# A change to a kernel

A Trainium2 kernel in raw Bass. Each change is traced through the code before it is run; then its result is given, and at the end why.

## The inputs

The reference program's inputs, by name, type and shape:

~~~text
x: float32 [2, 1024, 2048]
ctx_4096: float32 [2, 2048, 2048]
L0_xattn_x1_scale: float32 [1]
L0_xattn_x1_zp: float32 [1]
L0_xattn_x2_scale: float32 [1]
L0_xattn_x2_zp: float32 [1]
L0_ffn_weight_q3: int8 [131072, 12]
L0_ffn_weight_norm: float32 [131072, 1]
L0_ffn_bias: float32 [2048]
~~~

## The kernel

This version passes the check below. Parts that the changes do not touch are left out, as marked.

~~~python
import concourse.bass as bass
from concourse import mybir
from contextlib import ExitStack
P = 128
B, M, D = 2, 1024, 2048
N = 512
NC = D // N
T = D // P
RT = M // P
NT = B * RT
I = 4
G = NT // I
H1 = B * NC * RT // I
GROUP = 32
BYTES = D * 3 // 8
BP = BYTES // P
EPS = 1e-5
RSQRT_SEED = float(0x5F3759DF)
ROUND = 12582912.0
NEWTON = 3
XL = 7 + 3 * NEWTON
COLS = 32
# ... lines 23 to 29 stand in the diff
                                mybir.dt.int16, mybir.dt.uint8)
    ALU = mybir.AluOpType
    ACT = mybir.ActivationFunctionType
    AX = mybir.AxisListType
    x_rows = x.rearrange("b m n -> (b m) n")
    out_rows = out.rearrange("b m n -> (b m) n")
    x1_rows = nc.dram_tensor("x1_scratch", [NT * P, D], fp32, kind="Internal").ap()
    stack = ExitStack()
    with stack:
# ... lines 39 to 44 left out
        def u1T_rows(b, r, half):
            rows_ = W[:, NC - 1 - b].rearrange("p a t n -> p (a t n)")
            if half is None:
                return rows_[:, bass.ds(r * D, D)]
            return rows_[:, bass.ds(r * D + half * (D // 2), D // 2)]
# ... lines 50 to 54 left out
        full = sb("full", [P, D], fp32)
        quant = full[:, :].bitcast(i16)
        ctx_q = quant[:, 0:D]
        x_q = quant[:, D:2 * D]
        rows = sb("rows", [P, 2, D], fp16)
        full_h = full[:, :].bitcast(fp16).rearrange("p (a n) -> p a n", a=2)
        def y_parts(g, i):
            return full_h[:, :] if isinstance(g, int) and g == 0 and i % 2 == 1 else rows[:, :]
        def y_part(g, i, part):
            return y_parts(g, i)[:, part].rearrange("p (t q) -> p t q", t=T)
        def by_slice(row):
            return row.rearrange("p (q t) -> p t q", t=T)
        resid = sb("resid", [P, I, N], fp32)
        misc = sb("misc", [P, D], fp32)
# ... lines 69 to 73 left out
        norms_all = scratch[:, 0:2 * N]
        wtmp = scratch[:, 2 * N:5 * N]
        y_in = [full[:, :], scratch[:, 0:D]]
        wf = wtmp[:, 0:2 * N].rearrange("p (a n) -> p a n", a=2)
        codes = wf.bitcast(i32)
# ... lines 79 to 88 left out
        def raw(c):
            area = scratch[:, 0:2 * N] if c < 2 else spare[:, stage_at[c]:stage_at[c] + 2 * N]
            return (area.bitcast(u8)[:, 0:NC * BYTES].rearrange("p (o k) -> p o k", o=NC),
                    area[:, 3 * D // 8:D // 2].rearrange("p (o k) -> p o k", o=NC))
# ... lines 93 to 107 left out
        inv1, inv2, c1, c2, d1, d2, s12, d1c, s12d2, kd1, amax, gmax, wexp, wscale = (
# ... lines 109 to 126 left out
        normsall_loaded = sem("normsall_loaded")
        ctx_loaded = [sem(f"ctx_loaded{j}") for j in range(4)]
# ... lines 129 to 131 left out
        stored = [sem(f"stored{i}") for i in range(I)]
# ... lines 133 to 143 left out
        amax_ready = sem("amax_ready")
        wscale_link = sem("wscale_link")
        ctx_rounded = sem("ctx_rounded")
        u2_ready = sem("u2_ready")
# ... lines 148 to 158 left out
        x_rounded = sem("x_rounded")
# ... lines 160 to 165 left out
        acc_ready = sem("acc_ready")
        resid_ready = sem("resid_ready")
        tile_done = sem("tile_done")
# ... lines 169 to 180 left out
        word_link = sem("word_link")
        code_link = sem("code_link")
        wf_ready = sem("wf_ready")
        wh_ready = sem("wh_ready")
        wl_ready = sem("wl_ready")
        block = stack.enter_context(nc.Block())
        def tiles_before(h, i):
            return I * h + i + 1
# ... lines 189 to 195 stand in the diff
            def load_y0(i):
                if i == 0:
                    sp.wait_ge(acc_ready, RT * NC)
                    for n in range(I):
                        sp.wait_ge(stored[n], 16 * (RT - 1))
                sp.dma_start(y0_in[:, i], x1_rows[i * P:(i + 1) * P, :]).then_inc(y0_loaded[i], 16)
            def load_x1(g, i):
                y = g * I + i
                if isinstance(g, int) and g == 1 and i < 2:
# ... lines 205 to 208 left out
            def load_weights(c):
                if c == 0:
                    sp.wait_ge(amax_ready, 1)
                elif c == 1:
                    sp.wait_ge(code_link, 16)
                elif c == 2:
# ... lines 215 to 221 left out
            wn_chunks = wn.rearrange("g b -> (g b)").rearrange("(o p k) -> p o k", p=P, k=D // GROUP)
            for n, v in ((0, s1), (1, z1)):
                sp.dma_start(par[:, n:n + 1], v.partition_broadcast(P)).then_inc(par_loaded, 16)
            def first_x(m):
                if m >= 4:
                    sp.wait_ge(x_rounded, m - 3)
                left = 0
                if m < 2:
                    left = D // 2
                    sp.dma_start(x_in[:, m, 0:left], x_rows[m * P:(m + 1) * P, 0:left]).then_inc(x_left[m], 16)
                sp.dma_start(x_in[:, m % 4, left:D], x_rows[m * P:(m + 1) * P, left:D]).then_inc(x_loaded[m % 4], 16)
            def first_ctx(v, slot):
                if v >= 4:
                    sp.wait_ge(ctx_rounded, v - 3)
                src = ctx[0, v % 4 * 4 * P:(v % 4 + 1) * 4 * P, v // 4 * N:(v // 4 + 1) * N]
                sp.dma_start(ctx_in[:, slot].rearrange("p (t n) -> p t n", t=4),
                             src.rearrange("(t p) n -> p t n", p=P)).then_inc(ctx_loaded[slot], 16)
            for pair in range(2):
                for m in (2 * pair, 2 * pair + 1):
# ... lines 241 to 255 stand in the diff
                    if i % 2 == 1 and 2 * NC - 1 <= h <= 2 * NC + 1 and 0 <= 2 * (h - 2 * NC) + i // 2 + 1 < I:
                        load_y0(2 * (h - 2 * NC) + i // 2 + 1)
                    if i == I - 1 and h == H1 - 3:
                        load_weights(1)
                    if i == 0 and h == H1 - 1:
                        sp.wait_ge(bytesT_done, 2)
                        sp.dma_start(bias_0, bias[0:N].partition_broadcast(P)).then_inc(bias0_loaded, 16)
            sp.wait_ge(acc_ready, I * H1)
# ... lines 264 to 267 left out
            def load_resid2(n):
# ... lines 269 to 272 left out
                sp.wait_ge(stored[k % I], 16 * (k // I))
                sp.dma_start(resid[:, k % I], x1_rows[y * P:(y + 1) * P, c * N:(c + 1) * N]).then_inc(
                    resid_loaded[k % I], 16)
            def store_out(n):
                y, c = OUT_TILES[n]
                k = I * H1 + n
                sp.wait_ge(tile_done, k + 1)
                sp.dma_start(out_rows[y * P:(y + 1) * P, c * N:(c + 1) * N], resid[:, k % I]).then_inc(
                    stored[k % I], 16)
            for n in range(I - 1):
                load_resid2(n)
            for n, (y, c) in enumerate(OUT_TILES):
# ... lines 285 to 301 left out
            for i in range(I):
                sp.wait_ge(stored[i], 16 * (H1 + G * NC))
        @block.gpsimd
        def _(pool):
# ... lines 306 to 312 left out
            pool.wait_ge(amax_ready, 1)
            pool.partition_all_reduce(gmax, amax, P, bass.bass_isa.ReduceOp.max).then_inc(gmax_ready, 1)
            def save_x1(y, src):
                pool.dma_start(x1_rows[y * P:(y + 1) * P, :], src).then_inc(x1_saved[y % I], 16)
            def load_half(q):
# ... lines 318 to 320 left out
                pool.dma_start(x_half[:, a], x_rows[i * P:(i + 1) * P, a * D // 2:(a + 1) * D // 2]).then_inc(half_loaded[a], 16)
# ... lines 322 to 324 left out
            for i in range(I):
                pool.wait_ge(y0_loaded[i], 16)
                for c in range(NC):
                    a, k = c // 2, c % 2
                    pool.wait_ge(half_loaded[a], 16 * (i + 1))
                    part = y0_in[:, i, c * N:(c + 1) * N]
                    pool.tensor_tensor(part, part, x_half[:, a, k * N:(k + 1) * N], ALU.add).then_inc(x_added, 1)
# ... lines 332 to 343 left out
            for y in range(I, NT):
# ... lines 345 to 347 left out
                    q = (y - I) * NC + c
                    pool.wait_ge(piece_loaded[q % 2], 16 * (q // 2 + 1))
                    pool.tensor_tensor(y_row[:, c * N:(c + 1) * N], y_row[:, c * N:(c + 1) * N], x_piece[q % 2],
                                       ALU.add).then_inc(x_added, 1)
                    if q + 2 < (NT - I) * NC:
                        load_piece(q + 2)
                pool.wait_ge(x_added, (y + 1) * NC)
# ... lines 355 to 363 stand in the diff
                              src.rearrange("(t p) n -> p t n", p=P)).then_inc(ctx_loaded[slot], 16)
            def load_x(pair, a):
                slot = 2 * (pair % 2) + a
# ... lines 367 to 379 stand in the diff
                m, slot = pair * 2 + a, 2 * (pair % 2) + a
                act.wait_ge(x_loaded[slot], 16 * (pair // 2 + 1))
                act.wait_ge(xstat_link, pair * XL + XL)
                if not (isinstance(m, int) and m == 0):
                    act.wait_ge(u1_ready, m)
                act.activation(x_q, x_in[:, slot], ACT.Relu, bias=small[:, 6, slot:slot + 1],
                               scale=small[:, 5, slot:slot + 1]).then_inc(x_rounded, 1)
                if load is not None:
                    act.wait_ge(x_rounded, m + 1)
                    load_x(load, a)
            def transposed_x(pair, slot, b):
                m = pair * 2 + slot
                for a in range(2):
                    act.wait_ge(u1T_done, m * 2 + (a + 1))
                    act.activation(u1T_rows(b, m - RT * b, a), tp[a][:, :], ACT.Copy).then_inc(u1T_ready, 1)
            def transposed_left(m):
                act.wait_ge(u1T_done, m * 2 + 1)
                act.activation(u1T_rows(0, m, 0), tp[0][:, :], ACT.Copy).then_inc(u1T_ready, 2)
            def shift_rows(s):
                act.wait_ge(colsum_done, s + 1)
                act.activation(shift, psC[:, :], ACT.Copy, scale=d1c)
                act.activation(shift_f, psC[:, :], ACT.Copy, scale=d1c).then_inc(shift_high, 1)
# ... lines 402 to 408 stand in the diff
                act.wait_ge(bytesT_done, c + 1)
                act.wait_ge(wscale_link, 5)
                if c == 2:
                    act.wait_ge(yl_ready, I)
                elif c > 0:
                    act.wait_ge(wl_ready, UNITS * (c - c // 2))
                act.activation(scaled_of(c), psC[:, :], ACT.Copy, scale=wscale).then_inc(scaled_ready, 1)
                for w, (bank, half) in enumerate(((tpB, 0), (tpW, 1))):
# ... lines 417 to 421 left out
            def y_high(g, i):
                y = g * I + i
                if isinstance(g, int) and g == 0:
# ... lines 425 to 429 left out
                if isinstance(g, int) and g == 0:
# ... lines 431 to 433 left out
                if not (isinstance(g, int) and g == 0):
                    act.wait_ge(yT_ready, y * 16)
                elif y >= 2:
                    act.wait_ge(yT_ready, y * 16 - 16)
                elif y == 0:
                    act.wait_ge(u1T_done, 2 * NT)
                else:
                    act.wait_ge(u2_ready, 4 * B * NC)
                act.activation(y_part(g, i, 0), by_slice(src), ACT.Identity, bias=small[:, 6, i:i + 1],
                               scale=small[:, 5, i:i + 1]).then_inc(yh_ready, 1)
            def transpose_y(g, i):
                y = g * I + i
                act.wait_ge(yl_ready, y + 1)
                if not (isinstance(y, int) and y == 0):
                    act.wait_ge(yT_ready, y * 16)
# ... lines 449 to 458 stand in the diff
            act.activation(warm, par[:, 0:1], ACT.Relu)
            act.wait_ge(inv_ready, 2)
            round_ctx(0, 0)
            round_x(0, 0, None)
            round_ctx(0, 1)
            round_x(0, 1, None)
            transposed_x(0, 0, 0)
            round_ctx(1, 0)
            transposed_left(1)
            round_x(1, 0, None)
            round_ctx(1, 1)
            transposed_left(2)
            act.wait_ge(drv_ready, 1)
            shift_rows(0)
# ... lines 473 to 493 stand in the diff
                    def ctx_step(a):
                        round_ctx(h + 2, a)
                        if isinstance(j, int) and h + 3 >= 2 * B * NC:
                            return
                        act.wait_ge(ctx_rounded, h * 2 + (a + 5))
                        if isinstance(j, int):
                            load_ctx(2 * (h + 3) + a)
                        else:
                            (b0, c0), (b1, c1) = (((s + n) // NC, (s + n) % NC) for n in (1, 2))
                            row, nrow = b0 * D + (2 + a) * 4 * P, b1 * D + a * 4 * P
                            load_ctx_at(2 + a, j * (nrow - row) + row, j * ((c1 - c0) * N) + c0 * N)
# ... lines 505 to 524 stand in the diff
            shift_rows(B * NC - 1)
            y_high(0, 1)
            spread_shift(B * NC - 1)
            act.wait_ge(ctx_rounded, 4 * B * NC)
            transpose_y(0, 0)
            y_high(0, 2)
# ... lines 531 to 534 left out
            def later_tiles():
                for y in range(I, NT):
                    y_high(y // I, y % I)
                    if y < 2 * I:
                        act.wait_ge(acc_ready, I * (H1 + NC - 1) + y - I + 1)
                    else:
                        act.wait_ge(acc_ready, I * (H1 + NC) + (y - 2 * I) * NC + NC)
# ... lines 542 to 547 left out
            act.wait_ge(acc_ready, I * H1)
# ... lines 549 to 554 left out
        def _(dve):
# ... lines 556 to 567 left out
            def x_partial(pair, a, chunks=range(NC)):
                slot = 2 * (pair % 2) + a
                if pair == 0 and chunks[-1] < NC // 2:
                    dve.wait_ge(x_left[slot], 16)
                else:
                    dve.wait_ge(x_loaded[slot], 16 * (pair // 2 + 1))
                for c in chunks:
                    last = nc.vector.bn_stats(bn_x[:, a, c, :], x_in[:, slot, c * N:(c + 1) * N])
                if a == 1 and chunks[-1] == NC - 1:
                    last.then_inc(xstat_link, 1)
            def x_scale(pair):
                base = pair * XL
                cols = slice(2 * (pair % 2), 2 * (pair % 2) + 2)
                if pair >= 2:
                    dve.wait_ge(x_rounded, pair * 2 - 2)
                dve.wait_ge(xstat_link, base + 1)
                nc.vector.memset(small[:, 4, :], EPS)
                for a in range(2):
                    last = nc.vector.bn_aggr(mv_x[:, a, :], bn_x[:, a].rearrange("p c k -> p (c k)"))
                last.then_inc(xstat_link, 1)
                dve.wait_ge(xstat_link, base + 2)
                TT(small[:, 0, cols], mv_x[:, :, 1], small[:, 4, cols], ALU.add).then_inc(xstat_link, 1)
                dve.wait_ge(xstat_link, base + 3)
                rsqrt(cols, xstat_link, base + 3)
                TS(small[:, 5, cols], small[:, 1, cols], inv1, None, ALU.mult).then_inc(xstat_link, 1)
                dve.wait_ge(xstat_link, base + (5 + 3 * NEWTON))
                TT(small[:, 3, cols], mv_x[:, :, 0], small[:, 5, cols], ALU.mult).then_inc(xstat_link, 1)
                dve.wait_ge(xstat_link, base + (6 + 3 * NEWTON))
                TS(small[:, 6, cols], small[:, 3, cols], -1.0, par[:, 1:2], ALU.mult, ALU.add).then_inc(xstat_link, 1)
# ... lines 597 to 599 left out
            def take_x(pair, slot):
                m = pair * 2 + slot
                dve.wait_ge(x_rounded, m + 1)
                if not (isinstance(m, int) and m < 2):
                    dve.wait_ge(u1T_done, m * 2 - 2)
                TS(rows[:, slot], x_q, 255.0, c1, ALU.min, ALU.subtract).then_inc(u1_ready, 1)
# ... lines 606 to 612 stand in the diff
                dve.wait_ge(shift_high, s + 1)
                if s == 0:
                    dve.wait_ge(low_rows_ready, 1)
                STT(shift, shift, low_rows, shift_f, ALU.mult, ALU.subtract).then_inc(shift_ready, 1)
            def row_sums(b):
                dve.wait_ge(rowsum_done, RT * (b + 1))
                nc.vector.tensor_copy(rowsum[:, RT * b:RT * (b + 1)], sums[:, RT * b:RT * (b + 1)]).then_inc(rowsum_ready, 1)
            def finish_x1(h, i, s):
                dve.wait_ge(spread_ready, s + 1)
                if s > 0:
                    dve.wait_ge(stored[i], h * 16)
                elif h > 0:
                    dve.wait_ge(stored[i], 16)
                dve.wait_ge(acc_ready, h * I + (i + 1))
                STT(resid[:, i], acc[i][:, :], s12, column_term(s), ALU.mult, ALU.add).then_inc(tile_done, 1)
            def y_partial(src, i, last_one):
                for c in range(NC):
                    last = nc.vector.bn_stats(bn_1[:, i, c, :], src[:, c * N:(c + 1) * N])
                if last_one:
                    last.then_inc(ystat_link, 1)
            def y_scale(tiles, base):
                cols = slice(tiles[0], tiles[-1] + 1)
# ... lines 635 to 651 left out
            def take_y(g, i):
# ... lines 653 to 655 left out
                src = y0_in[:, i] if isinstance(g, int) and g == 0 else y_in[i % 2]
# ... lines 657 to 668 left out
            def weights_in(c):
# ... lines 670 to 673 left out
                nc.vector.tensor_copy(
                    norms_2[:, :, :].rearrange("p o (k two) -> p (o k) two", two=2),
                    norms_in.rearrange("p o k -> p (o k)").unsqueeze(2).to_broadcast(
                        [P, NC * D // GROUP, 2])).then_inc(norms2_ready, 1)
# ... lines 678 to 681 left out
            def weights_words(c):
                words = words_of(c)
                for w, (mid, low) in enumerate(((tpA[:, N:2 * N], tpA[:, 0:N]), (tpW[:, 0:N], tpB[:, N:2 * N]))):
                    dve.wait_ge(top_ready, c * 2 + 2)
                    wordf = words[:, w].bitcast(fp32)
                    STT(wordf, mid, 256.0, wordf, ALU.mult, ALU.add).then_inc(word_link, 1)
                    dve.wait_ge(word_link, c * 4 + (2 * w + 1))
                    STT(words[:, w], low, 1.0, wordf, ALU.mult, ALU.add).then_inc(word_link, 1)
            def weights_unit(n, c, word):
                words, scaled = words_of(0), scaled_of(0)
                dve.wait_ge(word_link, c * 4 + 4)
                if not (isinstance(n, int) and n == 0):
                    dve.wait_ge(wl_ready, n)
                    dve.wait_ge(code_link, n * 2)
                TS(codes[:, 0], words[:, word], 7, None, ALU.bitwise_and)
                TS(codes[:, 1], words[:, word], 3, 7, ALU.logical_shift_right, ALU.bitwise_and).then_inc(code_link, 1)
                dve.wait_ge(code_link, n * 2 + 1)
                TS(words[:, word], words[:, word], 6, None, ALU.logical_shift_right).then_inc(code_link, 1)
                dve.wait_ge(scaled_ready, c + 1)
                STT(wf, codes, -3.5, scaled.unsqueeze(1).to_broadcast([P, 2, N]), ALU.add, ALU.mult).then_inc(wf_ready, 1)
            def weights_low(n, c, t, src):
                dve.wait_ge(wh_ready, n + 1)
                TT(W[:, c, 1, bass.ds(t, 2), :], src, W[:, c, 0, bass.ds(t, 2), :], ALU.subtract).then_inc(wl_ready, 1)
# ... lines 705 to 725 left out
            x_partial(0, 0, range(0, 1))
# ... lines 727 to 729 left out
            x_partial(0, 0, range(1, 2))
# ... lines 731 to 733 left out
            x_partial(0, 0, range(2, 3))
# ... lines 735 to 737 left out
            x_partial(0, 0, range(3, 4))
            dve.wait_ge(drv_link, 4)
            TS(kd1, d1, float(D), None, ALU.mult)
            TT(s12d2, s12, d2, ALU.mult)
            TS(d1c, d1, -1.0 / COPIES, None, ALU.mult).then_inc(drv_ready, 1)
            x_partial(0, 1, range(0, 2))
            x_partial(0, 1, range(2, 4))
            dve.wait_ge(inv_ready, 2)
            x_scale(0)
            dve.wait_ge(drv_ready, 1)
            dve.wait_ge(const_set, 3)
            nc.vector.tensor_reduce(out=low_rows, in_=ident_f[:, :].rearrange("p (g k) -> p g k", k=COLS)[:, :, COPIES:COLS],
                                    axis=AX.XY, op=ALU.add).then_inc(low_rows_ready, 1)
            take_ctx(0, 0, 0, 0)
            take_x(0, 0)
            x_partial(1, 0, range(0, 2))
            take_ctx(0, 1, 0, 1)
            x_partial(1, 0, range(2, 4))
            take_x(0, 1)
            x_partial(1, 1)
            x_scale(1)
# ... lines 759 to 831 stand in the diff
                        finish_x1(h, 0, s)
                        if s <= NC:
                            y_tiles = ()
                        elif s == NC + 1:
                            y_tiles = (j,)
                        else:
                            y_tiles = (2, 3) if j == 0 else ()
                        for i in y_tiles:
                            dve.wait_ge(x_added, (i + 1) * NC)
                            y_partial(y0_in[:, i], i, i == I - 1)
# ... lines 842 to 850 stand in the diff
                        if j == 0:
                            take_y(0, 0)
                            finish_x1(h, 0, s)
                            finish_x1(h, 1, s)
                            take_y(0, 1)
                            finish_x1(h, 2, s)
                            weights_in(1)
                            finish_x1(h, 3, s)
                        else:
                            finish_x1(h, 0, s)
                            finish_x1(h, 1, s)
# ... lines 862 to 878 stand in the diff
            dve.wait_ge(bias0_loaded, 16)
            def residual(h, i, n, bias_part):
                dve.wait_ge(resid_loaded[i], (h - H1) * 16 + 16)
                STT(resid[:, i], resid[:, i], rowadd[:, bass.ds(n, 1)], bias_part,
                    ALU.add, ALU.add).then_inc(resid_ready, 1)
            def finish_out(h, i):
                dve.wait_ge(resid_ready, (h - H1) * I + (i + 1))
                dve.wait_ge(acc_ready, h * I + (i + 1))
                STT(resid[:, i], acc[i][:, :], wexp, resid[:, i], ALU.mult, ALU.add).then_inc(tile_done, 1)
# ... lines 888 to 897 left out
            def chunk_step(c):
# ... lines 899 to 905 left out
                for u in range(UNITS):
                    weights_unit2(w, u)
                    if u > 0:
                        weights_low(w * UNITS + u - 1, w, 2 * (u - 1), unit_buffers(w)[1][:, (u - 1) % 2])
# ... lines 910 to 917 left out
                weights_low(w * UNITS + UNITS - 1, w, 2 * (UNITS - 1), unit_buffers(w)[1][:, 1])
# ... lines 919 to 935 left out
        def _(pe):
            def transpose_x(pair, slot):
                m = pair * 2 + slot
                pe.wait_ge(u1_ready, m + 1)
                for a in range(2):
                    if a == 1 and 2 <= m <= 4:
                        pe.wait_ge(u1T_low, m - 1)
                    elif m > 0:
                        pe.wait_ge(u1T_ready, m * 2 + (a - 1))
                    for t in range(T // 2):
                        k = a * T // 2 + t
                        last = nc.tensor.transpose(tp[a][:, t * P:(t + 1) * P],
                                                   rows[:, slot, k * P:(k + 1) * P], ident_h[:, :])
                    last.then_inc(u1T_done, 1)
# ... lines 950 to 962 left out
            def sum_slices(s, q0, q1):
                if s > 0:
                    pe.wait_ge(spread_ready, s)
                for t in range(4 * q0, 4 * q1):
                    g = t % (P // COLS)
                    last = nc.tensor.matmul(psC[g * COLS:(g + 1) * COLS, :], ones_h[:, 0:COLS], u2[:, s % 2, t, :],
                                            start=(t < P // COLS), stop=(t >= T - P // COLS))
                if q1 == 4:
                    last.then_inc(colsum_done, 1)
            def slices1(i, s, r, ts):
                for t in ts:
                    last = nc.tensor.matmul(acc[i][:, :], u1T_rows(s // NC, r, None)[:, t * P:(t + 1) * P],
                                            u2[:, s % 2, t, :], start=(t == 0), stop=(t == T - 1))
                if ts[-1] == T - 1:
                    last.then_inc(acc_ready, 1)
            def sum_rows(s, r):
                b = s // NC
                for t in range(T):
                    last = nc.tensor.matmul(sums[:, bass.ds(RT * b + r, 1)], u1T_rows(b, r, None)[:, t * P:(t + 1) * P],
                                            ones_h[:, 0:1], start=(t == 0), stop=(t == T - 1))
                last.then_inc(rowsum_done, 1)
            def spread_columns(s):
                pe.wait_ge(shift_ready, s + 1)
                nc.tensor.matmul(psC[:, :], ones_h[:, :], shift, start=True, stop=True).then_inc(spread_done, 1)
            def product1(h, i, s, j):
                b = s // NC
                if s % NC == 0:
                    pe.wait_ge(u1T_ready, (j * I + (RT * b + i + 1)) * 2)
                    if s == 0 and j == 0:
                        pe.wait_ge(u1T_low, i)
                if not (isinstance(h, int) and h == 0):
                    pe.wait_ge(tile_done, h * I + (i + 1 - I))
# ... lines 995 to 1001 stand in the diff
                for t in range(T):
                    yh, yl = yT[:, i, 0, t, :], yT[:, i, 1, t, :]
                    wh, wl = W[:, c, 0, t, :], W[:, c, 1, t, :]
                    nc.tensor.matmul(acc[bank][:, :], yh, wh, start=(t == 0), stop=False)
                    nc.tensor.matmul(acc[bank][:, :], yh, wl, start=False, stop=False)
                    last = nc.tensor.matmul(acc[bank][:, :], yl, wh, start=False, stop=(t == T - 1))
                last.then_inc(acc_ready, 1)
# ... lines 1009 to 1011 left out
            for q in range(4):
                if q == 3:
                    transpose_x(1, 0)
                pe.wait_ge(u2_ready, q + 1)
                sum_slices(0, q, q + 1)
                for i in range(2):
                    if q == 0:
                        pe.wait_ge(u1T_ready, 2 * i + 2)
                        if i == 1:
                            pe.wait_ge(u1T_low, 1)
                    slices1(i, 0, i, range(4 * q, 4 * q + 4))
            sum_rows(0, 0)
            product1(0, 2, 0, 0)
            transpose_x(1, 1)
# ... lines 1026 to 1044 stand in the diff
                        if s == WPREP - 1 and j == 1 and i == I - 1:
                            pe.wait_ge(spread_ready, WPREP)
                            pe.wait_ge(u1T_ready, 2 * NT)
                            pe.wait_ge(rowsum_ready, 1)
                            transpose_weights(0)
                        product1(h, i, s, j)
                        if s == B * NC - 1 and (j, i) == (1, 0):
                            pe.wait_ge(spread_ready, B * NC)
# ... lines 1053 to 1060 stand in the diff
                pe.wait_ge(wl_ready, c * UNITS + UNITS)
                for i in range(I):
                    pe.wait_ge(yT_ready, i * 16 + 16)
                    product2((c + H1) * I + i, i, i, c)
                    if i == 2 and c + 2 < NC:
                        pe.wait_ge(word_link, 4 * (c + 2))
                        transpose_weights(c + 2)
# ... lines 1068 to 1073 left out
            with pe.Fori(1, G) as g:
# ... lines 1075 to 1078 left out
def kernel(**inputs):
# ... lines 1080 to 1091 left out
    args.append(nc.dram_tensor("out_0", (B, M, D), _mybir.dt.float32, kind="ExternalOutput").ap())
# ... lines 1093 to 1095 left out
~~~

## The check

Each version is built for the chip and then run in the instruction-level simulator with its race detector on. The run must end, and the outputs must be finite and agree with the reference within bounds. A version can fail by a data race, a semaphore race, a deadlock, NaN or inf, wrong values, a read of memory that it has not written, or a refusal by the build. The simulator fills memory that was never written with NaN and refuses most reads of bytes that still belong to an earlier tile.

## Change 1, to the kernel above

~~~diff
--- before.py
+++ after.py
@@ -23,7 +23,9 @@
 COPIES = COLS // 2
 YL = 7 + 3 * NEWTON
 UNITS = T // 2
-WPREP = 3
+WPREP = 4
+UNITS_AT = {8: (0, 1), 9: (2, 3), 10: (4,), 11: (5,), 12: (6,), 13: (7,)}
+HALVES = [(0, 0), (1, 0), (0, 1), (1, 1)] + [(s, j) for s in range(2, B * NC) for j in range(2)]
 OUT_TILES = [(y, c) for c in range(NC) for y in range(I)] + [(y, c) for y in range(I, NT) for c in range(NC)]
 def build(nc, x, ctx, s1, z1, s2, z2, wq, wn, bias, out):
     fp32, fp16, i32, i16, u8 = (mybir.dt.float32, mybir.dt.float16, mybir.dt.int32,
@@ -189,7 +191,7 @@
         @block.sync
         def _(sp):
             def store_x1(h, i):
-                s, j = h // 2, h % 2
+                s, j = HALVES[h]
                 n, c = RT * (s // NC) + I * j + i, s % NC
                 sp.wait_ge(tile_done, tiles_before(h, i))
                 sp.dma_start(x1_rows[n * P:(n + 1) * P, c * N:(c + 1) * N], resid[:, i]).then_inc(stored[i], 16)
@@ -241,15 +243,13 @@
                     first_x(m)
                 for v in (2 * pair, 2 * pair + 1):
                     first_ctx(v, (v + 2) % 4)
-            first_x(4)
-            first_x(5)
-            first_x(6)
-            first_x(7)
-            first_ctx(4, 2)
-            first_ctx(5, 3)
+            for v in range(4, 8):
+                first_ctx(v, (v + 2) % 4)
+            for m in range(4, 8):
+                first_x(m)
             sp.dma_start(norms_all.rearrange("p (o k) -> p o k", k=D // GROUP), wn_chunks).then_inc(normsall_loaded, 16)
             for h in range(H1):
-                if h == 4:
+                if h == 6:
                     load_weights(0)
                 for i in range(I):
                     store_x1(h, i)
@@ -355,9 +355,11 @@
                 save_x1(y, y_row)
         @block.scalar
         def _(act):
+            def ctx_slot(v):
+                return (v + 2) % 4 if v < 12 else 2 + v % 2
             def load_ctx(v):
                 b, c, q = v // 16, v // 4 % NC, v % 4
-                load_ctx_at(2 + v % 2, b * D + q * 4 * P, c * N)
+                load_ctx_at(ctx_slot(v), b * D + q * 4 * P, c * N)
             def load_ctx_at(slot, row, col):
                 src = ctx_rows[bass.ds(row, 4 * P), bass.ds(col, N)]
                 act.dma_start(ctx_in[:, slot].rearrange("p (t n) -> p t n", t=4),
@@ -367,13 +369,9 @@
                 act.dma_start(x_in[:, slot], x_rows[(pair * 2 + a) * P:(pair * 2 + a + 1) * P, :]).then_inc(x_loaded[slot], 16)
             def round_ctx(vp, a):
                 v = vp * 2 + a
-                if isinstance(vp, int) and vp < 2:
-                    slot = (v + 2) % 4
-                    act.wait_ge(ctx_loaded[slot], 16)
-                else:
-                    slot = 2 + a
-                    act.wait_ge(ctx_loaded[slot], vp * 16)
-                if not (isinstance(v, int) and v == 0):
+                slot = ctx_slot(v)
+                act.wait_ge(ctx_loaded[slot], 16 * (v // 4 + 1) if v < 12 else 16 * (vp - 2))
+                if v > 0:
                     act.wait_ge(u2_ready, v)
                 act.activation(ctx_q, ctx_in[:, slot], ACT.Relu, bias=par[:, 3:4], scale=inv2).then_inc(ctx_rounded, 1)
             def round_x(pair, a, load):
@@ -402,7 +400,7 @@
             def spread_shift(s):
                 act.wait_ge(spread_done, s + 1)
                 if s >= 2:
-                    act.wait_ge(tile_done, RT * (s - 1))
+                    act.wait_ge(tile_done, RT * (s - 1) if s > 2 else RT + I)
                 act.activation(column_term(s), psC[:, :], ACT.Copy, scale=s12).then_inc(spread_ready, 1)
             def weights_prep(c):
                 act.wait_ge(normsT_done, c + 1)
@@ -449,10 +447,11 @@
                 act.dma_start(yT[:, i].rearrange("p a t m -> p (a t) m"),
                               y_parts(g, i).rearrange("p a n -> p (a n)"), transpose=True).then_inc(yT_ready, 16)
             ctx_rows = ctx.rearrange("b k n -> (b k) n")
-            def ctx_unit(v):
+            def ctx_unit(v, load=None):
                 round_ctx(v // 2, v % 2)
-                act.wait_ge(ctx_rounded, v + 1)
-                load_ctx(v + 2)
+                if load is not None:
+                    act.wait_ge(ctx_rounded, v + 1)
+                    load_ctx(load)
             for n, v in ((2, s2), (3, z2)):
                 act.dma_start(par[:, n:n + 1], v.partition_broadcast(P)).then_inc(par_loaded, 16)
             act.wait_ge(par_loaded, 64)
@@ -473,21 +472,33 @@
             round_x(1, 1, None)
             transposed_left(3)
             spread_shift(0)
-            round_x(2, 0, 4)
-            round_x(2, 1, 4)
+            ctx_unit(4, 8)
+            ctx_unit(5, 9)
+            ctx_unit(6, 10)
+            round_x(2, 0, None)
+            ctx_unit(7, 11)
+            round_x(2, 1, None)
             transposed_x(2, 0, 0)
-            ctx_unit(4)
-            round_x(3, 0, 5)
+            shift_rows(1)
+            act.wait_ge(x_rounded, 6)
+            load_x(4, 0)
+            load_x(4, 1)
             transposed_x(2, 1, 0)
-            round_x(3, 1, 5)
-            ctx_unit(5)
+            spread_shift(1)
+            round_x(3, 0, None)
+            round_x(3, 1, None)
             transposed_x(3, 0, 0)
-            ctx_unit(6)
             transposed_x(3, 1, 0)
-            ctx_unit(7)
+            act.wait_ge(x_rounded, 8)
+            load_x(5, 0)
+            load_x(5, 1)
+            ctx_unit(8, 12)
+            ctx_unit(9, 13)
+            ctx_unit(10)
             round_x(4, 0, 6)
+            ctx_unit(11)
             round_x(4, 1, 6)
-            for s in range(1, B * NC - 1):
+            for s in range(2, B * NC - 1):
                 shift_rows(s)
                 def step(j):
                     h = j + 2 * s
@@ -505,20 +516,20 @@
                     ctx_step(0)
                     if j == 0:
                         spread_shift(s)
-                    if s in (1, 2):
-                        transposed_x(h + 2, 0, 1)
-                        if h < 5:
-                            round_x(h + 3, 0, h + 5 if h < 3 else None)
-                        transposed_x(h + 2, 1, 1)
+                    if h in (4, 5, 6, 7):
+                        transposed_x(h, 0, 1)
+                    if h in (4, 5, 6):
+                        round_x(h + 1, 0, h + 3 if h < 5 else None)
+                    if h in (4, 5, 6, 7):
+                        transposed_x(h, 1, 1)
                     ctx_step(1)
                     if s == B * NC - 2 and j == 1:
                         y_high(0, 0)
-                    if s in (1, 2) and h < 5:
-                        round_x(h + 3, 1, h + 5 if h < 3 else None)
-                    if s == 2 and j == 1:
+                    if h in (4, 5, 6):
+                        round_x(h + 1, 1, h + 3 if h < 5 else None)
+                    if h == 7:
                         weights_prep(0)
-                    if s >= WPREP:
-                        n = j + 2 * (s - WPREP)
+                    for n in UNITS_AT.get(h, ()):
                         weights_high(n, 0, n * 2, wf)
                 for j in range(2):
                     step(j)
@@ -606,7 +617,7 @@
             def take_ctx(vp, slot, s, q):
                 dve.wait_ge(ctx_rounded, vp * 2 + (slot + 1))
                 if s >= 2:
-                    dve.wait_ge(acc_ready, RT * (s - 1))
+                    dve.wait_ge(acc_ready, RT * (s - 1) if s > 2 else RT + I)
                 TS(u2[:, s % 2, bass.ds(q * 4, 4), :], ctx_q.rearrange("p (t n) -> p t n", t=4),
                    255.0, c2, ALU.min, ALU.subtract).then_inc(u2_ready, 1)
             def shift_low(s):
@@ -759,73 +770,88 @@
             take_ctx(1, 0, 0, 2)
             transposed_right(1)
             take_x(1, 0)
-            x_partial(2, 0)
             take_ctx(1, 1, 0, 3)
             transposed_right(2)
             shift_low(0)
             take_x(1, 1)
             transposed_right(3)
+            take_ctx(2, 0, 1, 0)
+            finish_x1(0, 0, 0)
+            x_partial(2, 0)
+            finish_x1(0, 1, 0)
+            take_ctx(2, 1, 1, 1)
             x_partial(2, 1)
+            finish_x1(0, 2, 0)
             x_scale(2)
-            for s in range(B * NC):
+            take_ctx(3, 0, 1, 2)
+            finish_x1(0, 3, 0)
+            take_x(2, 0)
+            take_ctx(3, 1, 1, 3)
+            shift_low(1)
+            x_partial(3, 0)
+            take_x(2, 1)
+            x_partial(3, 1)
+            finish_x1(1, 0, 1)
+            finish_x1(1, 1, 1)
+            finish_x1(1, 2, 1)
+            finish_x1(1, 3, 1)
+            x_scale(3)
+            take_x(3, 0)
+            take_x(3, 1)
+            finish_x1(2, 0, 0)
+            x_partial(4, 0)
+            finish_x1(2, 1, 0)
+            x_partial(4, 1)
+            finish_x1(2, 2, 0)
+            x_scale(4)
+            finish_x1(2, 3, 0)
+            take_ctx(4, 0, 2, 0)
+            take_ctx(4, 1, 2, 1)
+            x_partial(5, 0)
+            finish_x1(3, 0, 1)
+            take_ctx(5, 0, 2, 2)
+            take_x(4, 0)
+            x_partial(5, 1)
+            finish_x1(3, 1, 1)
+            take_ctx(5, 1, 2, 3)
+            take_x(4, 1)
+            finish_x1(3, 2, 1)
+            finish_x1(3, 3, 1)
+            row_sums(0)
+            dve.wait_ge(normsall_loaded, 16)
+            nc.vector.tensor_reduce(out=amax, in_=norms_all, axis=AX.X, op=ALU.max,
+                                    apply_absolute_value=True).then_inc(amax_ready, 1)
+            for s in range(2, B * NC):
                 b, c = s // NC, s % NC
-                if s > 0:
-                    shift_low(s)
+                shift_low(s)
                 if s == WPREP:
                     weights_words(0)
                 if s == NC + 1:
                     row_sums(1)
                 def step(j):
                     h = j + 2 * s
-                    n = j + 2 * (s - WPREP)
-                    if s == 0 and j == 0:
-                        x_partial(3, 0)
-                        finish_x1(h, 0, s)
-                        take_x(2, 0)
-                        x_partial(3, 1)
-                        finish_x1(h, 1, s)
-                        take_x(2, 1)
-                        x_scale(3)
-                        take_ctx(2, 0, 1, 0)
-                        finish_x1(h, 2, s)
-                        take_x(3, 0)
-                        finish_x1(h, 3, s)
-                        take_x(3, 1)
-                        x_partial(4, 0)
-                        take_ctx(2, 1, 1, 1)
-                        x_partial(4, 1)
-                    elif s == 0:
-                        finish_x1(h, 0, s)
-                        take_ctx(3, 0, 1, 2)
-                        finish_x1(h, 1, s)
-                        x_scale(4)
-                        take_ctx(3, 1, 1, 3)
-                        finish_x1(h, 2, s)
-                        take_x(4, 0)
-                        x_partial(5, 0)
-                        take_x(4, 1)
-                        x_partial(5, 1)
-                        finish_x1(h, 3, s)
-                    elif s in (1, 2):
-                        if h < 5:
-                            x_scale(h + 3)
-                        else:
+                    if s in (2, 3):
+                        pair = h + 1 if 3 <= h <= 6 else None
+                        part = h + 2 if 2 <= h <= 5 else None
+                        if pair:
+                            x_scale(pair)
+                        if h == 7:
                             weights_scale()
                         take_ctx(h + 2, 0, s + 1, j * 2)
-                        if h < 4:
-                            x_partial(h + 4, 0)
+                        if part:
+                            x_partial(part, 0)
                         finish_x1(h, 0, s)
-                        if h == 5:
+                        if h == 7:
                             weights_in(0)
                         finish_x1(h, 1, s)
-                        if h < 5:
-                            take_x(h + 3, 0)
+                        if pair:
+                            take_x(pair, 0)
                         take_ctx(h + 2, 1, s + 1, j * 2 + 1)
-                        if h < 4:
-                            x_partial(h + 4, 1)
+                        if part:
+                            x_partial(part, 1)
                         finish_x1(h, 2, s)
-                        if h < 5:
-                            take_x(h + 3, 1)
+                        if pair:
+                            take_x(pair, 1)
                         finish_x1(h, 3, s)
                     elif s < B * NC - 1:
                         take_ctx(h + 2, 0, s + 1, j * 2)
@@ -842,9 +868,13 @@
                         finish_x1(h, 1, s)
                         take_ctx(h + 2, 1, s + 1, j * 2 + 1)
                         finish_x1(h, 2, s)
-                        weights_unit(n, 0, (s - WPREP) // 2)
+                        units = UNITS_AT[h]
+                        if len(units) > 1:
+                            weights_unit(units[0], 0, units[0] // 4)
+                            weights_low(units[0], 0, units[0] * 2, wf)
+                        weights_unit(units[-1], 0, units[-1] // 4)
                         finish_x1(h, 3, s)
-                        weights_low(n, 0, n * 2, wf)
+                        weights_low(units[-1], 0, units[-1] * 2, wf)
                         if s == B * NC - 2 and j == 0:
                             y_scale(range(I), 0)
                     else:
@@ -862,17 +892,8 @@
                             take_y(0, 2)
                             finish_x1(h, 2, s)
                             finish_x1(h, 3, s)
-                if s < WPREP or s > NC:
-                    for j in range(2):
-                        step(j)
-                else:
-                    with dve.Fori(0, 2) as j:
-                        step(j)
-                if s == 1:
-                    row_sums(0)
-                    dve.wait_ge(normsall_loaded, 16)
-                    nc.vector.tensor_reduce(out=amax, in_=norms_all, axis=AX.X, op=ALU.max,
-                                            apply_absolute_value=True).then_inc(amax_ready, 1)
+                for j in range(2):
+                    step(j)
             dve.wait_ge(rowsum_ready, B)
             TS(rowadd[:, :], rowsum[:, :], kd1, s12d2, ALU.add, ALU.mult).then_inc(rowadd_link, 1)
             dve.wait_ge(rowadd_link, 1)
@@ -995,7 +1016,10 @@
                 slices1(i, s, j * I + i, range(T))
                 if (j, i) == (0, 1 if s < WPREP else 0):
                     spread_columns(s)
-                if s % NC == 0:
+                if (s, j, i) == (NC, 0, 1):
+                    pe.wait_ge(word_link, 4)
+                    sum_rows(s, 0)
+                if s % NC == 0 and (s, j, i) != (NC, 0, 0):
                     sum_rows(s, j * I + i)
             def product2(k, bank, i, c):
                 pe.wait_ge(tile_done, k + (1 - I))
@@ -1026,19 +1050,26 @@
             spread_columns(0)
             sum_rows(0, 1)
             product1(0, 3, 0, 0)
-            for i in range(2):
-                transpose_x(2, i)
-            for i in range(I):
-                product1(1, i, 0, 1)
-                if i < 2:
-                    transpose_x(3, i)
-            for s in range(1, B * NC):
+            for q in range(4):
+                pe.wait_ge(u2_ready, 4 + q + 1)
+                sum_slices(1, q, q + 1)
+                for i in range(I):
+                    if q == 0:
+                        pe.wait_ge(tile_done, i + 1)
+                    slices1(i, 1, i, range(4 * q, 4 * q + 4))
+                    if (q, i) in ((2, I - 1), (3, 0)):
+                        transpose_x(2, (q, i) == (3, 0))
+            spread_columns(1)
+            for h, (s, j) in enumerate(HALVES[2:4], start=2):
+                for i in range(I):
+                    if h == 2 and i < 2:
+                        transpose_x(3, i)
+                    product1(h, i, s, j)
+            for s in range(2, B * NC):
                 pe.wait_ge(u2_ready, 4 * (s + 1))
                 if s == WPREP:
                     pe.wait_ge(scaled_ready, 1)
                 sum_slices(s, 0, 4)
-                if s == NC:
-                    pe.wait_ge(word_link, 4)
                 def step(j):
                     h = j + 2 * s
                     for i in range(I):
@@ -1053,8 +1084,8 @@
                             pe.wait_ge(rowsum_ready, B)
                             pe.wait_ge(word_link, 4)
                             transpose_weights(1)
-                        if s in (1, 2) and i % 2 == 0:
-                            transpose_x(h + 2, i // 2)
+                        if h in (4, 5, 6, 7) and i < 2:
+                            transpose_x(h, i)
                 for j in range(2):
                     step(j)
             def chunk_products(c):
~~~

### Trace

1. Hunks in order.
 - Constants: `WPREP` 3 to 4; new `UNITS_AT` and `HALVES`.
 - `store_x1`: (s, j) from `HALVES[h]`; touches x1_rows, resid, stored.
 - SP preload: ctx units 4 to 7 into four slots, then x 4 to 7; `load_weights(0)` at h == 6.
 - ACT: `ctx_slot`, `round_ctx` thresholds, `spread_shift` threshold 12 at s = 2, `ctx_unit(v, load)`, a new prologue, loop from s = 2.
 - DVE: `take_ctx` threshold 12 at s = 2; an unrolled prologue for h = 0 to 3; loop from s = 2; unit schedule; Fori removed.
 - PE: the `word_link` wait moved later, to just before `sum_rows`; h = 1 becomes (s=1, j=0) in four quarters; loop from s = 2.

2. Which half is which? `HALVES` is (0,0), (1,0), (0,1), (1,1), then (2,0) onward. So h = 2 now has s = 0, and h = 1 has s = 1. For h = 4, index 4 is (2,0), equal to (h//2, h%2); for h = 15 it is (7,1). Stores of h = 0 to 3 use those pairs, and PE uses the same list for h = 2 and 3. Consistent.

3. Ctx slots. `(v + 2) % 4 if v < 12 else 2 + v % 2` sends v = 0, 4, 8, 12 to slot 2. Waits: v = 4 needs 32, v = 8 needs 48, and v = 12 (vp 6) needs `16 * (vp - 2)` = 64, the fourth load. v = 10 uses slot 0, third load, 48. v = 14 needs 80, the fifth on slot 2. Each refill follows `act.wait_ge(ctx_rounded, v + 1)` or `sp.wait_ge(ctx_rounded, v - 3)`. Counts agree. What ctx_in overlays is left out.

4. u2 reuse. For s = 2, `take_ctx` overwrites u2 half 0, last read by s = 0. Those products are h = 0 and h = 2, so acc_ready 4 + 4 + 4 = 12, and `RT + I` = 12. For s = 3, half 1 was last read by h = 3: acc_ready 16 = RT * 2. For s = 4, 24 covers h up to 5. TensorE completes matmuls in order, so the counts hold. `column_term` for s = 2 likewise waits tile_done 12, which includes h = 2.

5. Does the prologue deadlock? DVE: `take_ctx(2, 0, 1, 0)` gives u2_ready 5, which frees ACT unit 5; `finish_x1(0, 0, 0)` needs spread_ready 1, issued by ACT before unit 4. PE quarter 0 needs u2_ready 5 and tile_done 1 to 4. DVE reaches `finish_x1(0, 3, 0)` after ctx unit 6, for which ACT needs u2_ready 6, already given.
 PE at (q, i) = (2, 3) runs `transpose_x(2, 0)`, needing u1_ready 5 from `take_x(2, 0)`, which needs ACT `round_x(2, 0, None)`. ACT reaches it after unit 6. Quarter 3 needs u2_ready 8, given by `take_ctx(3, 1, 1, 3)`. Then colsum_done 2, `shift_rows(1)`, `shift_low(1)`, `take_x(2, 1)`, and `transpose_x(2, 1)` follow in turn.
 `spread_columns(1)` has shift_ready 2; `spread_shift(1)` follows `transposed_x(2, 1, 0)`, whose u1T_done 12 is already reachable. The slot argument is the bool `(q, i) == (3, 0)`, equal to 0 or 1 in arithmetic; its use as an index in `rows[:, slot, ...]` rests on the builder, which is not shown.

6. h = 2 on PE: `transpose_x(3, 0)` needs u1_ready 7, from `take_x(3, 0)` after `x_scale(3)` and h = 1's finishes. ACT's `round_x(3, 0, None)` follows `spread_shift(1)`. `product1(2, 0, 0, 1)` needs u1T_ready 10 and tile_done 5. `product1(2, 2, ...)` needs u1T_ready 14, from `transposed_x(3, 0, 0)`. All are reachable.

7. resid reuse. `finish_x1(h, i, s)` is not edited:
 `if s > 0: dve.wait_ge(stored[i], h * 16)`, `elif h > 0: dve.wait_ge(stored[i], 16)`.
 It overwrites `resid[:, i]`, and `store_x1` reads that buffer by DMA, adding 16 to stored[i] on completion. Before tile (h, i) there are h stores of slot i, so 16h is needed.
 - h = 0: no wait, none needed.
 - h = 1, s = 1: 16, correct.
 - h = 2, s = 0: the elif branch waits 16, while 32 is needed.
 - h = 3, s = 1: 48, correct. h = 4, s = 2: 64, correct.
 Formerly s = 0 came only with h = 0 and 1, so the literal 16 was right; the new call `finish_x1(2, 0, 0)` breaks that.

8. Does another wait order it? The store of (1, 0) starts after `sp.wait_ge(tile_done, tiles_before(h, i))` with value 5, and raises stored[0] from 16 to 32. Between `finish_x1(1, 0, 1)` and `finish_x1(2, 0, 0)`, DVE runs three more finishes (i = 1 to 3, each waiting stored 16), `x_scale(3)` and `take_x(3, 0)`, `take_x(3, 1)`. Their waits are on xstat_link, x_rounded and u1T_done, plus spread_ready 1 and acc_ready 9 in the finish.
 ACT and PE get these from tile_done, u1_ready and u2_ready. None of them waits for stored. PE's `product1(2, 0, 0, 1)` waits tile_done 5, the DVE write, not the DMA. SP waits for stored only in `load_y0` and later code, after acc_ready 32.
 The Trainium skill's DMA page says that the ordering available is the completion semaphore reaching its full count; 16 here is the first store's count. The DMA read of `resid[:, 0]` for h = 1 and the DVE write for h = 2 are therefore unordered. The same holds for i = 1, 2, 3. In the worst case, x1 rows of s = 1 would receive h = 2's values.

9. Remaining places. `row_sums(0)` needs rowsum_done 8: h = 0 and h = 2 give all eight. `UNITS_AT` covers units 0 to 7 over h = 8 to 13, and `units[-1] // 4` gives word 0 for 0 to 3 and word 1 for 4 to 7. At h = 8, `weights_unit(1, ...)` waits wl_ready 1, supplied by the preceding `weights_low(0, ...)`. `load_weights(0)` at h = 6 waits amax_ready, which DVE raises before s = 2. `load_y0(0)` still waits acc_ready 32. Nothing earlier than step 7 stands out.

10. Weighing: the missing store wait holds on every schedule as an absent ordering, whatever the timing, and comes early, at h = 2. Wrong values would be only its timing-dependent consequence. The bool index is a minor unresolved doubt. Forecast: the race detector reports the write of `resid[:, i]` by `finish_x1(2, i, 0)` against the store of h = 1.

Verdict before the run: it fails with a data race (chance of passing: 5 in 100).

### Result

The version failed with a data race.

~~~text
RaceCondition: Single-core race (core 0)
WRITE(resid) without proper synchronization with prior op READ(resid) that updates stored0 to 32, but this WRITE only waited on stored0 >= 16. The prior op is SDMA packets on HWDGE queue of SP (qSPDynamicHW) engines 0,1,2,3,4,5,6,7,8,9,10,11,12,13,14,15 (#25 on engine 0).
Prior Instruction I-90 :  SP DMACopy wait:S[tile_done]>=5 out=[dt.float32@x1_scratch_set+512:[[2048, 128], [1, 512]]] in=[dt.float32@resid_set:[[2048, 128], [1, 512]]] queue=qSPDynamicHW mode=Copy oob_is_err=True cce_op=AluOpType.bypass single_packet=False ant_dge_precooked=True  update:S[stored0]+=16
Current Instruction I-1663 : DVE TensorScalarPtr wait:S[acc_ready]>=9 out=[dt.float32@resid_set:[[2048, 128], [1, 512]]] in=[dt.float32@acc0_set:[[512, 128], [1, 512]], dt.float32@drv_set+6:[[16, 128], [1, 1]], dt.float32@misc_set+1024:[[2048, 128], [1, 512]]] op0=AluOpType.mult reverse0=False op1=AluOpType.add reverse1=False apply_transpose=False is_tensor_scalar_addr=False is_scalar_tensor_tensor=True is_tensor_tensor_scan=False negate_second_output=False  update:S[tile_done]++1
~~~

## Trying a fix

Step 7 found this fault. The message's read is the store of (1, 0), which waits tile_done 5 and raises stored0 to 32; its write is `finish_x1(2, 0, 0)`, at acc_ready 9, which waited only stored0 16. A repair has to supply `h * 16` when s is 0.

~~~diff
--- before.py
+++ after.py
@@ -634,5 +634,5 @@
                     dve.wait_ge(stored[i], h * 16)
                 elif h > 0:
-                    dve.wait_ge(stored[i], 16)
+                    dve.wait_ge(stored[i], h * 16)
                 dve.wait_ge(acc_ready, h * I + (i + 1))
                 STT(resid[:, i], acc[i][:, :], s12, column_term(s), ALU.mult, ALU.add).then_inc(tile_done, 1)
~~~

The four tiles of h = 2 now wait for 32, the full count of the two earlier stores of their slot. SP issues the second store after the finish of h = 1 without needing h = 2, so no cycle of waits arises. The other printed counts for u2, column_term and the ctx slots agree. What remains is a second fault behind this one, above all in left-out overlays of the ctx slots and in the moved weight units. Chance of passing: 80 in 100.

The patched version passed the check.

The run confirms that the literal 16 was the whole failure: with `h * 16` the check passes, though the patched version was not run on a chip. The patch cures the fault. It adds only the order that reuse of `resid[:, i]` needs at h = 2, and gives up no part of the change. The feared second fault in left-out overlays or moved weight units did not show. The printed code shows no other such literal to mend.

## Why change 1 failed

The deciding rule is on the DMA page of the Trainium skill: a transfer is settled only when its semaphore has the full increment, so where a wait on the stores' semaphore guards the reuse of a buffer, it has to count every earlier store of it. In the passing kernel s = 0 meant h = 0 or 1, which made the literal exact; every later half had s > 0. On a chip a late store could send h = 2's values to h = 1's rows of `x1_scratch`; not run.

The trace in hindsight. The forecast was right. Step 7 decided it by counting the earlier stores, and step 8 ruled out other orderings; both hold. Step 5 left open whether a bool index is accepted: the patched version keeps it and passes, so the check accepts it. Steps 3 and 8 rest partly on left-out lines, the ctx_in overlay and the `rsqrt` body. Step 8's claim for i = 1, 2, 3 follows from the code, but the message names only slot 0.

To carry over. When a change reorders loop halves, recheck each wait whose threshold is a literal chosen by one index (here s) while the semaphore counts another (h): recompute how many DMA completions must precede each buffer reuse.
